# A change to a kernel

A Trainium2 kernel in Tile for eight cores. Each change is traced through the code before it is run; then its result is given, and at the end why.

## The inputs

From the reference program:

~~~python
kernel_name = 'mk_xattn_ffn_d1_seqx_r8_e52e14'
~~~

The reference program's inputs, by name, type and shape, before any split over the cores:

~~~text
x: bfloat16 [32, 56, 128]
ctx_1024: bfloat16 [32, 1500, 128]
L0_xattn_Wq: bfloat16 [128, 128]
L0_xattn_Wk: bfloat16 [128, 128]
L0_xattn_Wv: bfloat16 [128, 128]
L0_xattn_gru_wih: bfloat16 [384, 128]
L0_xattn_gru_whh: bfloat16 [384, 128]
L0_xattn_gru_bih: bfloat16 [384]
L0_xattn_gru_bhh: bfloat16 [384]
L0_xattn_slot_norm_w: bfloat16 [128]
L0_xattn_input_norm_w: bfloat16 [128]
L0_ffn_router_w: bfloat16 [8, 128]
L0_ffn_w1: bfloat16 [8, 512, 128]
L0_ffn_w2: bfloat16 [8, 128, 512]
~~~

## The kernel

This version passes the check below.

~~~python
import concourse.bass as bass
from concourse import mybir
from concourse.masks import make_identity
dt = mybir.dt
AF = mybir.ActivationFunctionType
AL = mybir.AluOpType
AX = mybir.AxisListType
BF = dt.bfloat16
F32 = dt.float32
D = 128
NB = 4
K = 56
T = 2 * K
MP = 125
C = 12
E = 8
H = 512
SCALE = D ** -0.5
def input_shard_spec():
    sh = ("core_a", "core_b", "hbm")
    return {"x": (sh, None, None), "ctx_1024": (sh, None, None)}
def kernel(tc, ins, outs):
    nc = tc.nc
    x, ctx = ins["x"], ins["ctx_1024"]
    Wq, Wk, Wv = ins["L0_xattn_Wq"], ins["L0_xattn_Wk"], ins["L0_xattn_Wv"]
    wih, whh = ins["L0_xattn_gru_wih"], ins["L0_xattn_gru_whh"]
    bih, bhh = ins["L0_xattn_gru_bih"], ins["L0_xattn_gru_bhh"]
    w_s, w_i = ins["L0_xattn_slot_norm_w"], ins["L0_xattn_input_norm_w"]
    rw, w1, w2 = ins["L0_ffn_router_w"], ins["L0_ffn_w1"], ins["L0_ffn_w2"]
    with (
        tc.sbuf_pool(name="sb", bufs=1) as sb,
        tc.sbuf_pool(name="wk", bufs=2) as wk,
        tc.tile_pool(name="ps", bufs=1, space=bass.MemoryType.PSUM) as ps,
    ):
        def sc_tile():
            return ps.tile([128, 2, 512], F32, name="sc", tag="sc", bufs=2)
        def sm_tile():
            return ps.tile([128, 512], F32, name="sm", tag="sm", bufs=2)
        xt = [sb.tile([T, D], BF, name=f"xt{g}") for g in range(2)]
        P = sb.tile([128, NB, C, D], BF, name="P")
        Pn = sb.tile([128, NB, C, D], BF, name="Pn")
        PT = [sb.tile([D, C, 128], BF, name=f"PT{b}") for b in range(NB)]
        wqk = sb.tile([D, 3, D], BF, name="wqk")
        wg = sb.tile([D, 6, D], BF, name="wg")
        bmat = sb.tile([128, D], BF, name="bmat")
        wcol = sb.tile([D, 2], BF, name="wcol")
        rwn = sb.tile([128, D], BF, name="rwn")
        w1T = sb.tile([D, E * H], BF, name="w1T")
        w2T = sb.tile([128, 4, E * D], BF, name="w2T")
        nc.gpsimd.memset(bmat[:], 0.0)
        nc.gpsimd.memset(rwn[:], 0.0)
        for g in range(2):
            nc.sync.dma_start(out=xt[g][:], in_=x[2 * g:2 * g + 2].rearrange("b k d -> (b k) d"))
        def load_ctx(b):
            nc.sync.dma_start(out=P[:MP, b], in_=ctx[b].rearrange("(p c) d -> p c d", c=C))
        load_ctx(0)
        for i, w in enumerate((Wq, Wk, Wv)):
            nc.scalar.dma_start(out=wqk[:, i], in_=w[:, :])
        nc.scalar.dma_start(out=wcol[:, 0:1], in_=w_s.rearrange("(d o) -> d o", o=1))
        nc.scalar.dma_start(out=wcol[:, 1:2], in_=w_i.rearrange("(d o) -> d o", o=1))
        load_ctx(1)
        nc.scalar.dma_start(out=wg[:, 0:3], in_=wih.rearrange("(g o) d -> o g d", g=3))
        nc.scalar.dma_start(out=wg[:, 3:6], in_=whh.rearrange("(g o) d -> o g d", g=3))
        nc.scalar.dma_start(out=bmat[0:3, :], in_=bih.rearrange("(g d) -> g d", g=3))
        nc.scalar.dma_start(out=bmat[3:6, :], in_=bhh.rearrange("(g d) -> g d", g=3))
        load_ctx(2)
        load_ctx(3)
        nc.scalar.dma_start(out=rwn[:E, :], in_=rw[:, :])
        nc.sync.dma_start_transpose(out=w1T[:], in_=w1.rearrange("e h d -> (e h) d"))
        nc.sync.dma_start_transpose(out=w2T[:], in_=w2.rearrange("e d h -> (e d) h"))
        ident = sb.tile([128, 128], BF, name="ident")
        make_identity(nc, ident[:])
        ones = sb.tile([128, 128], BF, name="ones")
        nc.vector.memset(ones[:], 1.0)
        eps = sb.tile([128, 1], F32, name="eps")
        nc.vector.memset(eps[:], 1e-6)
        nhalf = sb.tile([128, 16], F32, name="nhalf")
        nc.gpsimd.memset(nhalf[:], -0.5)
        for b in range(NB):
            nc.gpsimd.memset(PT[b][:, :, MP:128], 0.0)
        nc.scalar.preload_act_table_set("natural_log_exp_and_others")
        wcf = sb.tile([D, 3], F32, name="wcf")
        nc.vector.tensor_copy(wcf[:, 0:2], wcol[:])
        nc.vector.tensor_scalar(wcf[:, 2:3], wcol[:, 1:2], SCALE, None, AL.mult)
        selc = sb.tile([128, 4], BF, name="selc")
        nc.vector.tensor_tensor(selc[:, 0:2], ident[:, 0:2], ident[:, 3:5], AL.add)
        nc.vector.tensor_scalar(selc[:, 2:3], ident[:, 5:6], 0.5, None, AL.mult)
        nc.vector.tensor_copy(selc[:, 3:4], ident[:, 2:3])
        sel = sb.tile([128, 4, T], BF, name="sel")
        nc.vector.tensor_copy(sel[:], selc[:].unsqueeze(2).broadcast_to([128, 4, T]))
        t = sm_tile()
        nc.tensor.matmul(t[:, :D], lhsT=wqk[:, 0], rhs=wqk[:, 1], start=True, stop=True)
        Mw = sb.tile([D, D], BF, name="Mw")
        nc.vector.tensor_scalar(Mw[:], t[:, :D], wcf[:, 0:1], None, AL.mult)
        tw = ps.tile([128, 6, D], BF, name="tw", tag="acc", bufs=1)
        for i in range(6):
            nc.tensor.transpose(tw[:, i], wg[:, i], ident[:])
        wihT = sb.tile([D, 3, D], BF, name="wihT")
        whhT = sb.tile([D, 3, D], BF, name="whhT")
        nc.vector.tensor_copy(wihT[:], tw[:, 0:3])
        nc.vector.tensor_copy(whhT[:, 0:2], tw[:, 3:5])
        nc.vector.tensor_scalar(whhT[:, 2], tw[:, 5], 0.5, None, AL.mult)
        t = sm_tile()
        nc.tensor.matmul(t[:, :3 * D], lhsT=wqk[:, 2], rhs=wihT[:].rearrange("p a b -> p (a b)"), start=True, stop=True)
        wx = sb.tile([D, 3, D], BF, name="wx")
        nc.vector.tensor_scalar(wx[:].rearrange("p a b -> p (a b)"), t[:, :3 * D], wcf[:, 1:2], None, AL.mult)
        def prep_ctx(b):
            ss = wk.tile([128, C], F32, name="ss", tag="ss")
            for c in range(C):
                junk = wk.tile([128, D], BF, name="junk", tag="junk")
                if c % 2:
                    nc.vector.tensor_tensor_reduce(out=junk[:MP], in0=P[:MP, b, c], in1=P[:MP, b, c], op0=AL.mult, op1=AL.add, scale=1.0, scalar=0.0, accum_out=ss[:MP, c:c + 1])
                else:
                    nc.scalar.activation(junk[:MP], P[:MP, b, c], AF.Square, accum_out=ss[:MP, c:c + 1])
            ls = wk.tile([128, C], F32, name="ls", tag="ls")
            rs = wk.tile([128, C], F32, name="rs", tag="rs")
            nc.scalar.activation(ls[:MP], ss[:MP], AF.Ln, scale=1.0 / D, bias=eps[:MP])
            nc.scalar.activation(rs[:MP], ls[:MP], AF.Exp, scale=-0.5)
            nc.vector.tensor_tensor(Pn[:MP, b], P[:MP, b], rs[:MP].unsqueeze(2).broadcast_to([MP, C, D]), AL.mult)
            for h in range(2):
                tp = ps.tile([128, 6, 128], BF, name="tp", tag="sc", bufs=2)
                for c in range(6):
                    nc.tensor.transpose(tp[:, c, :MP], Pn[:MP, b, h * 6 + c], ident[:MP, :MP])
                if h:
                    nc.scalar.copy(PT[b][:, h * 6:h * 6 + 6, :MP], tp[:, :, :MP])
                else:
                    nc.vector.tensor_copy(PT[b][:, h * 6:h * 6 + 6, :MP], tp[:, :, :MP])
        def layernorm(src, out, tagp):
            st = wk.tile([T, 6], F32, name="st", tag="st")
            mv = wk.tile([T, 2], F32, name="mv", tag="mv")
            nc.vector.bn_stats(out=st[:], in_=src)
            nc.vector.bn_aggr(out=mv[:], in_=st[:])
            ve = wk.tile([T, 1], F32, name="ve", tag="ve")
            nc.vector.tensor_scalar(ve[:], mv[:, 1:2], 1e-5, None, AL.add)
            rd = wk.tile([T, 1], F32, name="rd", tag="rd")
            nc.gpsimd.tensor_tensor(rd[:], ve[:], nhalf[:T, 0:1], AL.pow)
            nc.vector.tensor_scalar(out, src, mv[:, 0:1], rd[:], AL.subtract, AL.mult)
        hb = [None, None]
        def init_h(g):
            h0 = wk.tile([T, D], BF, name="h0", tag="h0")
            layernorm(xt[g][:], h0[:], "x")
            tp = ps.tile([128, T], BF, name="tph", tag="sm", bufs=2)
            nc.tensor.transpose(tp[:], h0[:], ident[:T, :T])
            hb[g] = wk.tile([D, T], BF, name="hb", tag=f"hb{g}")
            nc.vector.tensor_copy(hb[g][:], tp[:])
        def bcast(col):
            t = sm_tile()
            nc.tensor.matmul(t[:, :T], lhsT=col.broadcast_to([T, 128]), rhs=ident[:T, :T], start=True, stop=True)
            return t
        def make_u(g):
            sq = wk.tile([D, T], BF, name="sq", tag="sq")
            nc.vector.tensor_tensor(sq[:], hb[g][:], hb[g][:], AL.mult)
            t = sm_tile()
            nc.tensor.matmul(t[:, :T], lhsT=Mw[:], rhs=hb[g][:], start=True, stop=True)
            ur = wk.tile([D, T], F32, name="ur", tag="ur")
            nc.scalar.activation(ur[:], t[:, :T], AF.Copy, scale=wcf[:, 2:3])
            t2 = sm_tile()
            nc.tensor.matmul(t2[:T, 0:1], lhsT=sq[:], rhs=ones[:, 0:1], start=True, stop=True)
            ms = wk.tile([T, 1], F32, name="ms", tag="ms")
            nc.vector.tensor_scalar(ms[:], t2[:T, 0:1], 1.0 / D, 1e-6, AL.mult, AL.add)
            rc = wk.tile([T, 1], BF, name="rc", tag="rc")
            nc.gpsimd.tensor_tensor(rc[:], ms[:], nhalf[:T, 0:1], AL.pow)
            rb = bcast(rc[:])
            u = wk.tile([D, T], BF, name="u", tag=f"u{g}")
            nc.vector.tensor_tensor(u[:], ur[:], rb[:, :T], AL.mult)
            return u
        def attn(g, u):
            e = wk.tile([128, 2, K, C], BF, name="e", tag=f"e{g}")
            acc = ps.tile([128, 512], F32, name="acc", tag="acc", bufs=1)
            for j in range(2):
                b = 2 * g + j
                sc = sc_tile()
                for c in range(C):
                    nc.tensor.matmul(sc[:, c // 6, (c % 6) * K:(c % 6 + 1) * K], lhsT=PT[b][:, c], rhs=u[:, j * K:(j + 1) * K], start=True, stop=True)
                nc.scalar.activation(e[:, j].rearrange("p k (h c) -> p h c k", h=2), sc[:, :, :6 * K].rearrange("p h (c k) -> p h c k", c=6), AF.Exp)
                S = wk.tile([128, C], F32, name="S", tag="S")
                nc.vector.reduce_sum(out=S[:], in_=e[:, j].rearrange("p k c -> p c k"), axis=AX.X)
                R = wk.tile([128, C], BF, name="R", tag="R")
                with nc.allow_low_precision(reason="softmax weights are bf16"):
                    nc.vector.reciprocal(out=R[:], in_=S[:])
                nc.vector.tensor_tensor(e[:, j], e[:, j], R[:].unsqueeze(1).broadcast_to([128, K, C]), AL.mult)
            ef = e[:].rearrange("p b k c -> p (b k) c")
            s1 = sm_tile()
            for c in range(C):
                nc.tensor.matmul(s1[:T, 0:1], lhsT=ef[:MP, :, c], rhs=ones[:MP, 0:1], start=c == 0, stop=c == C - 1)
            for j in range(2):
                for c in range(C):
                    nc.tensor.matmul(acc[:, j * K:(j + 1) * K], lhsT=Pn[:MP, 2 * g + j, c], rhs=e[:MP, j, :, c], start=c == 0, stop=c == C - 1)
            sv = wk.tile([T, 1], F32, name="sv", tag="sv")
            nc.vector.tensor_scalar(sv[:], s1[:T, 0:1], 1e-6, None, AL.add)
            ri = wk.tile([T, 1], BF, name="ri", tag="ri")
            with nc.allow_low_precision(reason="attention row scale is bf16"):
                nc.vector.reciprocal(out=ri[:], in_=sv[:])
            rb = bcast(ri[:])
            ub = wk.tile([D, T], F32, name="ub", tag="ub")
            nc.scalar.copy(ub[:], acc[:, :T])
            un = wk.tile([D, T], BF, name="un", tag="un")
            nc.vector.tensor_tensor(un[:], ub[:], rb[:, :T], AL.mult)
            return un
        def gru(g, un):
            G = ps.tile([128, 512], F32, name="G", tag="gru", bufs=1)
            nc.tensor.matmul(G[:, :4 * T], lhsT=bmat[:], rhs=sel[:].rearrange("p a b -> p (a b)"), start=True, stop=False, skip_group_check=True)
            for i in range(3):
                nc.tensor.matmul(G[:, i * T:(i + 1) * T], lhsT=whhT[:, i], rhs=hb[g][:], start=False, stop=False, skip_group_check=True)
            for i, r in ((0, 0), (1, 1), (2, 3)):
                nc.tensor.matmul(G[:, r * T:(r + 1) * T], lhsT=wx[:, i], rhs=un[:], start=False, stop=i == 2, skip_group_check=True)
            tz = wk.tile([D, 2, T], F32, name="tz", tag="tz")
            nc.scalar.activation(tz[:].rearrange("p a b -> p (a b)"), G[:, :2 * T], AF.Tanh, scale=0.5)
            m = wk.tile([D, T], F32, name="m", tag="m")
            nc.vector.scalar_tensor_tensor(m[:], tz[:, 0], 1.0, G[:, 2 * T:3 * T], AL.add, AL.mult)
            m2 = wk.tile([D, T], F32, name="m2", tag="m2")
            nc.vector.tensor_tensor(m2[:], m[:], G[:, 3 * T:4 * T], AL.add)
            n = wk.tile([D, T], F32, name="n", tag="n")
            nc.scalar.activation(n[:], m2[:], AF.Tanh)
            dd = wk.tile([D, T], F32, name="dd", tag="dd")
            nc.vector.tensor_tensor(dd[:], hb[g][:], n[:], AL.subtract)
            ee = wk.tile([D, T], F32, name="ee", tag="ee")
            nc.vector.scalar_tensor_tensor(ee[:], tz[:, 1], 1.0, dd[:], AL.add, AL.mult)
            hb[g] = wk.tile([D, T], BF, name="hb", tag=f"hb{g}")
            nc.vector.scalar_tensor_tensor(hb[g][:], ee[:], 0.5, n[:], AL.mult, AL.add)
        rwT = sb.tile([D, E], BF, name="rwT")
        xn = sb.tile([D, 2, T], BF, name="xn")
        xr = [sb.tile([T, D], F32, name=f"xr{g}") for g in range(2)]
        gate = [sb.tile([T, E], F32, name=f"gate{g}") for g in range(2)]
        def pre_ffn(g):
            tp = ps.tile([T, 128], BF, name="tpo", tag="sm", bufs=2)
            nc.tensor.transpose(tp[:], hb[g][:], ident[:])
            nc.vector.tensor_tensor(xr[g][:], tp[:], xt[g][:], AL.add)
            y = wk.tile([T, D], BF, name="y", tag="y")
            layernorm(xr[g][:], y[:], "y")
            tq = ps.tile([128, T], BF, name="tq", tag="sm", bufs=2)
            nc.tensor.transpose(tq[:], y[:], ident[:T, :T])
            nc.vector.tensor_copy(xn[:, g], tq[:])
            lg = sm_tile()
            nc.tensor.matmul(lg[:T, :E], lhsT=xn[:, g], rhs=rwT[:], start=True, stop=True)
            l = wk.tile([T, E], F32, name="l", tag="l")
            nc.vector.tensor_copy(l[:], lg[:T, :E])
            m8 = wk.tile([T, 8], F32, name="m8", tag="m8")
            nc.vector.max(out=m8[:], in_=l[:])
            nm = wk.tile([T, 1], F32, name="nm", tag="nm")
            nc.vector.tensor_scalar(nm[:], m8[:, 0:1], -1.0, None, AL.mult)
            ex = wk.tile([T, E], F32, name="ex", tag="ex")
            es = wk.tile([T, 1], F32, name="es", tag="es")
            nc.scalar.activation(ex[:], l[:], AF.Exp, bias=nm[:], accum_out=es[:])
            ri = wk.tile([T, 1], F32, name="ri2", tag="ri2")
            nc.vector.reciprocal(out=ri[:], in_=es[:])
            mk = wk.tile([T, E], F32, name="mk", tag="mk")
            nc.vector.tensor_scalar(mk[:], l[:], m8[:, 1:2], ri[:], AL.is_ge, AL.mult)
            nc.vector.tensor_tensor(gate[g][:], ex[:], mk[:], AL.mult)
        for g in range(2):
            init_h(g)
        us = [make_u(0), make_u(1)]
        for b in range(NB):
            prep_ctx(b)
        tr = ps.tile([128, 128], BF, name="tr", tag="sm", bufs=2)
        nc.tensor.transpose(tr[:], rwn[:], ident[:])
        nc.vector.tensor_copy(rwT[:], tr[:, :E])
        for it in range(3):
            for g in range(2):
                un = attn(g, us[g])
                gru(g, un)
                if it < 2:
                    us[g] = make_u(g)
        for g in range(2):
            pre_ffn(g)
        hT = sb.tile([128, E, 4, 2 * T], BF, name="hT")
        for e in range(E):
            hp = sc_tile()
            for q in range(4):
                nc.tensor.matmul(hp[:, q // 2, (q % 2) * 2 * T:(q % 2 + 1) * 2 * T], lhsT=w1T[:, e * H + q * 128:e * H + (q + 1) * 128], rhs=xn[:].rearrange("p a b -> p (a b)"), start=True, stop=True)
            nc.scalar.activation(hT[:, e].rearrange("p (h q) t -> p h (q t)", h=2), hp[:, :, :4 * T], AF.Gelu)
            for g in range(2):
                yp = sm_tile()
                for q in range(4):
                    nc.tensor.matmul(yp[:T, :D], lhsT=hT[:, e, q, g * T:(g + 1) * T], rhs=w2T[:, q, e * D:(e + 1) * D], start=q == 0, stop=q == 3)
                nc.vector.scalar_tensor_tensor(xr[g][:], yp[:T, :D], gate[g][:, e:e + 1], xr[g][:], AL.mult, AL.add)
        mine = sb.tile([T, 2, D], BF, name="mine")
        every = sb.tile([T, 8, 2 * D], BF, name="every")
        for g in range(2):
            nc.vector.tensor_copy(mine[:, g], xr[g][:])
        with tc.collective(replica_groups=[list(range(8))], shared_outs=[every[:]], sems=1) as cc:
            (recv,) = cc.sems
            cc.remote_dma_broadcast_einops(every[:], mine[:].rearrange("p a b -> p (a b)"), remote_sem=recv, repeat="R p f -> S p R f")
            cc.wait_inc(recv, 16, acquire=[every[:]])
        o = outs[0].rearrange("(r g j) k d -> (j k) r g d", r=8, g=2)
        ev = every[:].rearrange("p r (g d) -> p r g d", g=2)
        for g in range(2):
            nc.sync.dma_start(out=o[:, :, g], in_=ev[:, :, g])
~~~

## The check

Each version is built for the chip and then run in the instruction-level simulator with its race detector on. The run must end, and the outputs must be finite and agree with the reference within bounds. A version can fail by a data race, a semaphore race, a deadlock, NaN or inf, wrong values, a read of memory that it has not written, or a refusal by the build. The simulator fills memory that was never written with NaN and refuses most reads of bytes that still belong to an earlier tile. Tile gives a tile its slot at its first write; tiles of one tag take their slots in the order in which the code first writes them, while other ready work may be reordered; a deadlock over slots is found when the kernel is built. The race detector takes semaphore waits and drains, with what follows from them, as order. Queue order serves between TensorE's matmuls and transposes, except in the row-tile case below; on another engine it does not order a compute instruction's write after an earlier compute instruction's read, whatever the distance. It also counts as data races, when nothing orders them, two engines on one PSUM bank and 32-partition quadrant, reads included; two matmuls from different row tiles of one tiling mode into one bank and quadrant; and two Pool instructions in which different Q7 cores both read or both write the same 16 partitions, the cores being counted from each operand's start partition. A wait on an engine's compute instruction covers its earlier compute instructions. Most reads of SBUF or PSUM bytes last written under another tensor's name are refused, padding included.

## Change 1, to the kernel above

~~~diff
--- before.py
+++ after.py
@@ -1,3 +1,4 @@
+import heapq
 import concourse.bass as bass
 from concourse import mybir
 from concourse.masks import make_identity
@@ -34,9 +35,11 @@
     ):
         def sc_tile():
             return ps.tile([128, 2, 512], F32, name="sc", tag="sc", bufs=2)
-        def sm_tile():
-            return ps.tile([128, 512], F32, name="sm", tag="sm", bufs=2)
-        xt = [sb.tile([T, D], BF, name=f"xt{g}") for g in range(2)]
+        def sm_tile(g):
+            return ps.tile([128, 512], F32, name="sm", tag=f"sm{g}", bufs=2)
+        def smb_tile(g, w):
+            return ps.tile([128, w], BF, name="smb", tag=f"sm{g}", bufs=2)
+        xt = sb.tile([T, 2, D], BF, name="xt")
         P = sb.tile([128, NB, C, D], BF, name="P")
         Pn = sb.tile([128, NB, C, D], BF, name="Pn")
         PT = [sb.tile([D, C, 128], BF, name=f"PT{b}") for b in range(NB)]
@@ -47,237 +50,355 @@
         rwn = sb.tile([128, D], BF, name="rwn")
         w1T = sb.tile([D, E * H], BF, name="w1T")
         w2T = sb.tile([128, 4, E * D], BF, name="w2T")
-        nc.gpsimd.memset(bmat[:], 0.0)
-        nc.gpsimd.memset(rwn[:], 0.0)
-        for g in range(2):
-            nc.sync.dma_start(out=xt[g][:], in_=x[2 * g:2 * g + 2].rearrange("b k d -> (b k) d"))
         def load_ctx(b):
             nc.sync.dma_start(out=P[:MP, b], in_=ctx[b].rearrange("(p c) d -> p c d", c=C))
         load_ctx(0)
-        for i, w in enumerate((Wq, Wk, Wv)):
-            nc.scalar.dma_start(out=wqk[:, i], in_=w[:, :])
-        nc.scalar.dma_start(out=wcol[:, 0:1], in_=w_s.rearrange("(d o) -> d o", o=1))
-        nc.scalar.dma_start(out=wcol[:, 1:2], in_=w_i.rearrange("(d o) -> d o", o=1))
+        nc.sync.dma_start(out=xt[:], in_=x.rearrange("(g j) k d -> (j k) g d", g=2))
         load_ctx(1)
-        nc.scalar.dma_start(out=wg[:, 0:3], in_=wih.rearrange("(g o) d -> o g d", g=3))
-        nc.scalar.dma_start(out=wg[:, 3:6], in_=whh.rearrange("(g o) d -> o g d", g=3))
-        nc.scalar.dma_start(out=bmat[0:3, :], in_=bih.rearrange("(g d) -> g d", g=3))
-        nc.scalar.dma_start(out=bmat[3:6, :], in_=bhh.rearrange("(g d) -> g d", g=3))
+        nc.sync.dma_start(out=wqk[:, 0], in_=Wq[:, :])
+        nc.sync.dma_start(out=wqk[:, 1], in_=Wk[:, :])
         load_ctx(2)
         load_ctx(3)
-        nc.scalar.dma_start(out=rwn[:E, :], in_=rw[:, :])
+        nc.sync.dma_start(out=wg[:, 0:3], in_=wih.rearrange("(g o) d -> o g d", g=3))
+        nc.sync.dma_start(out=wg[:, 3:6], in_=whh.rearrange("(g o) d -> o g d", g=3))
         nc.sync.dma_start_transpose(out=w1T[:], in_=w1.rearrange("e h d -> (e h) d"))
         nc.sync.dma_start_transpose(out=w2T[:], in_=w2.rearrange("e d h -> (e d) h"))
+        nhalf = sb.tile([128, 1], F32, name="nhalf")
+        nc.gpsimd.memset(nhalf[:], -0.5)
         ident = sb.tile([128, 128], BF, name="ident")
         make_identity(nc, ident[:])
+        nc.gpsimd.dma_start(out=wcol[:, 0:1], in_=w_s.rearrange("(d o) -> d o", o=1))
+        nc.gpsimd.dma_start(out=wcol[:, 1:2], in_=w_i.rearrange("(d o) -> d o", o=1))
+        nc.gpsimd.dma_start(out=wqk[:, 2], in_=Wv[:, :])
+        nc.vector.memset(bmat[:], 0.0)
+        nc.vector.memset(rwn[:], 0.0)
+        nc.gpsimd.dma_start(out=bmat[0:3, :], in_=bih.rearrange("(g d) -> g d", g=3))
+        nc.gpsimd.dma_start(out=bmat[3:6, :], in_=bhh.rearrange("(g d) -> g d", g=3))
+        nc.gpsimd.dma_start(out=rwn[:E, :], in_=rw[:, :])
         ones = sb.tile([128, 128], BF, name="ones")
         nc.vector.memset(ones[:], 1.0)
         eps = sb.tile([128, 1], F32, name="eps")
         nc.vector.memset(eps[:], 1e-6)
-        nhalf = sb.tile([128, 16], F32, name="nhalf")
-        nc.gpsimd.memset(nhalf[:], -0.5)
         for b in range(NB):
-            nc.gpsimd.memset(PT[b][:, :, MP:128], 0.0)
+            nc.vector.memset(PT[b][:, :, MP:128], 0.0)
         nc.scalar.preload_act_table_set("natural_log_exp_and_others")
+        identf = sb.tile([128, 128], F32, name="identf")
+        selc = sb.tile([128, 4], BF, name="selc")
+        sel = sb.tile([128, 4, T], BF, name="sel")
         wcf = sb.tile([D, 3], F32, name="wcf")
-        nc.vector.tensor_copy(wcf[:, 0:2], wcol[:])
-        nc.vector.tensor_scalar(wcf[:, 2:3], wcol[:, 1:2], SCALE, None, AL.mult)
-        selc = sb.tile([128, 4], BF, name="selc")
-        nc.vector.tensor_tensor(selc[:, 0:2], ident[:, 0:2], ident[:, 3:5], AL.add)
-        nc.vector.tensor_scalar(selc[:, 2:3], ident[:, 5:6], 0.5, None, AL.mult)
-        nc.vector.tensor_copy(selc[:, 3:4], ident[:, 2:3])
-        sel = sb.tile([128, 4, T], BF, name="sel")
-        nc.vector.tensor_copy(sel[:], selc[:].unsqueeze(2).broadcast_to([128, 4, T]))
-        t = sm_tile()
-        nc.tensor.matmul(t[:, :D], lhsT=wqk[:, 0], rhs=wqk[:, 1], start=True, stop=True)
         Mw = sb.tile([D, D], BF, name="Mw")
-        nc.vector.tensor_scalar(Mw[:], t[:, :D], wcf[:, 0:1], None, AL.mult)
-        tw = ps.tile([128, 6, D], BF, name="tw", tag="acc", bufs=1)
-        for i in range(6):
-            nc.tensor.transpose(tw[:, i], wg[:, i], ident[:])
         wihT = sb.tile([D, 3, D], BF, name="wihT")
         whhT = sb.tile([D, 3, D], BF, name="whhT")
-        nc.vector.tensor_copy(wihT[:], tw[:, 0:3])
-        nc.vector.tensor_copy(whhT[:, 0:2], tw[:, 3:5])
-        nc.vector.tensor_scalar(whhT[:, 2], tw[:, 5], 0.5, None, AL.mult)
-        t = sm_tile()
-        nc.tensor.matmul(t[:, :3 * D], lhsT=wqk[:, 2], rhs=wihT[:].rearrange("p a b -> p (a b)"), start=True, stop=True)
         wx = sb.tile([D, 3, D], BF, name="wx")
-        nc.vector.tensor_scalar(wx[:].rearrange("p a b -> p (a b)"), t[:, :3 * D], wcf[:, 1:2], None, AL.mult)
+        rwT = sb.tile([D, E], F32, name="rwT")
+        def fold_qk():
+            nc.vector.tensor_copy(wcf[:, 0:2], wcol[:])
+            nc.vector.tensor_scalar(wcf[:, 2:3], wcol[:, 1:2], SCALE, None, AL.mult)
+            t = sm_tile(0)
+            nc.tensor.matmul(t[:, :D], lhsT=wqk[:, 0], rhs=wqk[:, 1], start=True, stop=True)
+            nc.vector.tensor_scalar(Mw[:], t[:, :D], wcf[:, 0:1], None, AL.mult)
+        def fold_gru():
+            nc.vector.tensor_tensor(selc[:, 0:2], ident[:, 0:2], ident[:, 3:5], AL.add)
+            nc.vector.tensor_scalar(selc[:, 2:3], ident[:, 5:6], 0.5, None, AL.mult)
+            nc.vector.tensor_copy(selc[:, 3:4], ident[:, 2:3])
+            nc.gpsimd.tensor_copy(sel[:], selc[:].unsqueeze(2).broadcast_to([128, 4, T]))
+            nc.gpsimd.tensor_copy(identf[:], ident[:])
+            yield 0.2
+            tw = smb_tile(1, 6 * D)
+            for i in range(6):
+                nc.tensor.transpose(tw[:, i * D:(i + 1) * D], wg[:, i], ident[:])
+            yield 0.7
+            nc.scalar.copy(wihT[:].rearrange("p a b -> p (a b)"), tw[:, 0:3 * D])
+            nc.vector.tensor_copy(whhT[:, 0:2].rearrange("p a b -> p (a b)"), tw[:, 3 * D:5 * D])
+            nc.vector.tensor_scalar(whhT[:, 2], tw[:, 5 * D:6 * D], 0.5, None, AL.mult)
+            yield 0.5
+            t = sm_tile(1)
+            nc.tensor.matmul(t[:, :3 * D], lhsT=wqk[:, 2], rhs=wihT[:].rearrange("p a b -> p (a b)"), start=True, stop=True)
+            nc.vector.tensor_scalar(wx[:].rearrange("p a b -> p (a b)"), t[:, :3 * D], wcf[:, 1:2], None, AL.mult)
+            yield 0.5
+            tr = smb_tile(1, 128)
+            nc.tensor.transpose(tr[:], rwn[:], ident[:])
+            nc.vector.tensor_copy(rwT[:], tr[:, :E])
+            traced.add("gru")
         def prep_ctx(b):
+            sq = wk.tile([128, C, D], BF, name="sqc", tag="sqc")
+            if b == 0:
+                nc.vector.tensor_tensor(sq[:MP, :6], P[:MP, b, :6], P[:MP, b, :6], AL.mult)
+                nc.scalar.activation(sq[:MP, 6:], P[:MP, b, 6:], AF.Square)
+            else:
+                nc.scalar.activation(sq[:MP], P[:MP, b], AF.Square)
+            yield 1.0
+            sst = sm_tile(b // 2)
+            ssp = sst[:MP, :96].rearrange("p (c d) -> p c d", c=C)
+            for i in range(16):
+                nc.tensor.matmul(ssp, lhsT=ident[:MP, :MP], rhs=sq[:MP, :, i * 8:(i + 1) * 8], start=i == 0, stop=i == 15)
+            yield 1.0
             ss = wk.tile([128, C], F32, name="ss", tag="ss")
-            for c in range(C):
-                junk = wk.tile([128, D], BF, name="junk", tag="junk")
-                if c % 2:
-                    nc.vector.tensor_tensor_reduce(out=junk[:MP], in0=P[:MP, b, c], in1=P[:MP, b, c], op0=AL.mult, op1=AL.add, scale=1.0, scalar=0.0, accum_out=ss[:MP, c:c + 1])
-                else:
-                    nc.scalar.activation(junk[:MP], P[:MP, b, c], AF.Square, accum_out=ss[:MP, c:c + 1])
+            nc.vector.reduce_sum(out=ss[:MP], in_=ssp, axis=AX.X)
             ls = wk.tile([128, C], F32, name="ls", tag="ls")
-            rs = wk.tile([128, C], F32, name="rs", tag="rs")
+            rs = wk.tile([128, C, 2], BF, name="rs", tag="rs")
             nc.scalar.activation(ls[:MP], ss[:MP], AF.Ln, scale=1.0 / D, bias=eps[:MP])
-            nc.scalar.activation(rs[:MP], ls[:MP], AF.Exp, scale=-0.5)
-            nc.vector.tensor_tensor(Pn[:MP, b], P[:MP, b], rs[:MP].unsqueeze(2).broadcast_to([MP, C, D]), AL.mult)
+            nc.scalar.activation(rs[:MP], ls[:MP].unsqueeze(2).broadcast_to([MP, C, 2]), AF.Exp, scale=-0.5)
+            yield 0.6
+            nc.vector.tensor_tensor(
+                Pn[:MP, b].rearrange("p c (d t) -> p c d t", t=2),
+                P[:MP, b].rearrange("p c (d t) -> p c d t", t=2),
+                rs[:MP].unsqueeze(2).broadcast_to([MP, C, D // 2, 2]), AL.mult)
+            yield 0.9
             for h in range(2):
                 tp = ps.tile([128, 6, 128], BF, name="tp", tag="sc", bufs=2)
                 for c in range(6):
                     nc.tensor.transpose(tp[:, c, :MP], Pn[:MP, b, h * 6 + c], ident[:MP, :MP])
+                yield 0.6
                 if h:
                     nc.scalar.copy(PT[b][:, h * 6:h * 6 + 6, :MP], tp[:, :, :MP])
                 else:
                     nc.vector.tensor_copy(PT[b][:, h * 6:h * 6 + 6, :MP], tp[:, :, :MP])
-        def layernorm(src, out, tagp):
-            st = wk.tile([T, 6], F32, name="st", tag="st")
-            mv = wk.tile([T, 2], F32, name="mv", tag="mv")
+            traced.add(f"ctx{b}")
+        traced = set()
+        def after(name):
+            while name not in traced:
+                yield 0.1
+        def layernorm(g, src, out):
+            st = wk.tile([T, 6], F32, name="st", tag=f"st{g}")
+            mv = wk.tile([T, 2], F32, name="mv", tag=f"mv{g}")
             nc.vector.bn_stats(out=st[:], in_=src)
             nc.vector.bn_aggr(out=mv[:], in_=st[:])
-            ve = wk.tile([T, 1], F32, name="ve", tag="ve")
+            ve = wk.tile([T, 1], F32, name="ve", tag=f"ve{g}")
             nc.vector.tensor_scalar(ve[:], mv[:, 1:2], 1e-5, None, AL.add)
-            rd = wk.tile([T, 1], F32, name="rd", tag="rd")
+            yield 0.4
+            rd = wk.tile([T, 1], F32, name="rd", tag=f"rd{g}")
             nc.gpsimd.tensor_tensor(rd[:], ve[:], nhalf[:T, 0:1], AL.pow)
+            yield 0.6
             nc.vector.tensor_scalar(out, src, mv[:, 0:1], rd[:], AL.subtract, AL.mult)
+            yield 0.2
         hb = [None, None]
+        hf = [None, None]
+        us = [None, None]
         def init_h(g):
-            h0 = wk.tile([T, D], BF, name="h0", tag="h0")
-            layernorm(xt[g][:], h0[:], "x")
-            tp = ps.tile([128, T], BF, name="tph", tag="sm", bufs=2)
+            h0 = wk.tile([T, D], BF, name="h0", tag=f"h0{g}")
+            yield from layernorm(g, xt[:, g], h0[:])
+            tp = smb_tile(g, T)
             nc.tensor.transpose(tp[:], h0[:], ident[:T, :T])
             hb[g] = wk.tile([D, T], BF, name="hb", tag=f"hb{g}")
             nc.vector.tensor_copy(hb[g][:], tp[:])
-        def bcast(col):
-            t = sm_tile()
+            hf[g] = hb[g]
+            yield 0.4
+            traced.add(f"h{g}")
+        def bcast(g, col):
+            t = sm_tile(g)
             nc.tensor.matmul(t[:, :T], lhsT=col.broadcast_to([T, 128]), rhs=ident[:T, :T], start=True, stop=True)
             return t
         def make_u(g):
-            sq = wk.tile([D, T], BF, name="sq", tag="sq")
+            sq = wk.tile([D, T], BF, name="sq", tag=f"sq{g}")
             nc.vector.tensor_tensor(sq[:], hb[g][:], hb[g][:], AL.mult)
-            t = sm_tile()
+            t = sm_tile(g)
             nc.tensor.matmul(t[:, :T], lhsT=Mw[:], rhs=hb[g][:], start=True, stop=True)
-            ur = wk.tile([D, T], F32, name="ur", tag="ur")
+            ur = wk.tile([D, T], F32, name="ur", tag=f"ur{g}")
             nc.scalar.activation(ur[:], t[:, :T], AF.Copy, scale=wcf[:, 2:3])
-            t2 = sm_tile()
+            yield 0.2
+            t2 = sm_tile(g)
             nc.tensor.matmul(t2[:T, 0:1], lhsT=sq[:], rhs=ones[:, 0:1], start=True, stop=True)
-            ms = wk.tile([T, 1], F32, name="ms", tag="ms")
+            ms = wk.tile([T, 1], F32, name="ms", tag=f"ms{g}")
             nc.vector.tensor_scalar(ms[:], t2[:T, 0:1], 1.0 / D, 1e-6, AL.mult, AL.add)
-            rc = wk.tile([T, 1], BF, name="rc", tag="rc")
+            yield 0.3
+            rc = wk.tile([T, 1], BF, name="rc", tag=f"rc{g}")
             nc.gpsimd.tensor_tensor(rc[:], ms[:], nhalf[:T, 0:1], AL.pow)
-            rb = bcast(rc[:])
+            yield 0.6
+            rb = bcast(g, rc[:])
             u = wk.tile([D, T], BF, name="u", tag=f"u{g}")
             nc.vector.tensor_tensor(u[:], ur[:], rb[:, :T], AL.mult)
-            return u
-        def attn(g, u):
+            us[g] = u
+            yield 0.4
+        Sall = sb.tile([128, 12, C], F32, name="Sall")
+        def attn(g, it):
+            u = us[g]
             e = wk.tile([128, 2, K, C], BF, name="e", tag=f"e{g}")
-            acc = ps.tile([128, 512], F32, name="acc", tag="acc", bufs=1)
-            for j in range(2):
-                b = 2 * g + j
+            scs = []
+            yield from after(f"ctx{2 * g}")
+            yield from after(f"ctx{2 * g + 1}")
+            def scores(j):
                 sc = sc_tile()
+                scs.append(sc)
                 for c in range(C):
-                    nc.tensor.matmul(sc[:, c // 6, (c % 6) * K:(c % 6 + 1) * K], lhsT=PT[b][:, c], rhs=u[:, j * K:(j + 1) * K], start=True, stop=True)
-                nc.scalar.activation(e[:, j].rearrange("p k (h c) -> p h c k", h=2), sc[:, :, :6 * K].rearrange("p h (c k) -> p h c k", c=6), AF.Exp)
-                S = wk.tile([128, C], F32, name="S", tag="S")
-                nc.vector.reduce_sum(out=S[:], in_=e[:, j].rearrange("p k c -> p c k"), axis=AX.X)
-                R = wk.tile([128, C], BF, name="R", tag="R")
+                    nc.tensor.matmul(sc[:, c // 6, (c % 6) * K:(c % 6 + 1) * K], lhsT=PT[2 * g + j][:, c], rhs=u[:, j * K:(j + 1) * K], start=True, stop=True)
+            def expo(j):
+                nc.scalar.activation(e[:, j].rearrange("p k (h c) -> p h c k", h=2), scs[j][:, :, :6 * K].rearrange("p h (c k) -> p h c k", c=6), AF.Exp)
+            def ksum(j):
+                ef = e[:, j].rearrange("p k c -> p (k c)")
+                for i in range(8):
+                    nc.tensor.matmul(scs[j][:, 0, 400:484], lhsT=ident[:], rhs=ef[:, i * 84:(i + 1) * 84], start=i == 0, stop=i == 7)
+            def norm(j):
+                S = Sall[:, it * 4 + g * 2 + j]
+                nc.vector.reduce_sum(out=S, in_=scs[j][:, 0, 400:484].rearrange("p (k c) -> p c k", c=C), axis=AX.X)
+                R = wk.tile([128, C], BF, name="R", tag=f"R{g}")
                 with nc.allow_low_precision(reason="softmax weights are bf16"):
-                    nc.vector.reciprocal(out=R[:], in_=S[:])
+                    nc.vector.reciprocal(out=R[:], in_=S)
                 nc.vector.tensor_tensor(e[:, j], e[:, j], R[:].unsqueeze(1).broadcast_to([128, K, C]), AL.mult)
+            scores(0)
+            yield 0.6
+            expo(0)
+            scores(1)
+            yield 0.6
+            expo(1)
+            ksum(0)
+            yield 0.6
+            norm(0)
+            ksum(1)
+            yield 0.8
+            norm(1)
+            yield 0.4
+            acc = sm_tile(g)
+            for c in range(C):
+                nc.tensor.matmul(acc[:, 0:K], lhsT=Pn[:MP, 2 * g, c], rhs=e[:MP, 0, :, c], start=c == 0, stop=c == C - 1)
+            yield 0.5
             ef = e[:].rearrange("p b k c -> p (b k) c")
-            s1 = sm_tile()
+            s1 = sm_tile(g)
             for c in range(C):
                 nc.tensor.matmul(s1[:T, 0:1], lhsT=ef[:MP, :, c], rhs=ones[:MP, 0:1], start=c == 0, stop=c == C - 1)
-            for j in range(2):
-                for c in range(C):
-                    nc.tensor.matmul(acc[:, j * K:(j + 1) * K], lhsT=Pn[:MP, 2 * g + j, c], rhs=e[:MP, j, :, c], start=c == 0, stop=c == C - 1)
-            sv = wk.tile([T, 1], F32, name="sv", tag="sv")
+            for c in range(C):
+                nc.tensor.matmul(acc[:, K:T], lhsT=Pn[:MP, 2 * g + 1, c], rhs=e[:MP, 1, :, c], start=c == 0, stop=c == C - 1)
+            yield 0.4
+            sv = wk.tile([T, 1], F32, name="sv", tag=f"sv{g}")
             nc.vector.tensor_scalar(sv[:], s1[:T, 0:1], 1e-6, None, AL.add)
-            ri = wk.tile([T, 1], BF, name="ri", tag="ri")
+            ri = wk.tile([T, 1], BF, name="ri", tag=f"ri{g}")
             with nc.allow_low_precision(reason="attention row scale is bf16"):
                 nc.vector.reciprocal(out=ri[:], in_=sv[:])
-            rb = bcast(ri[:])
-            ub = wk.tile([D, T], F32, name="ub", tag="ub")
+            yield 0.3
+            rb = bcast(g, ri[:])
+            ub = wk.tile([D, T], F32, name="ub", tag=f"ub{g}")
             nc.scalar.copy(ub[:], acc[:, :T])
-            un = wk.tile([D, T], BF, name="un", tag="un")
+            yield 0.3
+            un = wk.tile([D, T], BF, name="un", tag=f"un{g}")
             nc.vector.tensor_tensor(un[:], ub[:], rb[:, :T], AL.mult)
-            return un
-        def gru(g, un):
-            G = ps.tile([128, 512], F32, name="G", tag="gru", bufs=1)
+            yield 0.3
+            yield from after("gru")
+            G = sm_tile(g)
             nc.tensor.matmul(G[:, :4 * T], lhsT=bmat[:], rhs=sel[:].rearrange("p a b -> p (a b)"), start=True, stop=False, skip_group_check=True)
             for i in range(3):
                 nc.tensor.matmul(G[:, i * T:(i + 1) * T], lhsT=whhT[:, i], rhs=hb[g][:], start=False, stop=False, skip_group_check=True)
             for i, r in ((0, 0), (1, 1), (2, 3)):
                 nc.tensor.matmul(G[:, r * T:(r + 1) * T], lhsT=wx[:, i], rhs=un[:], start=False, stop=i == 2, skip_group_check=True)
-            tz = wk.tile([D, 2, T], F32, name="tz", tag="tz")
+            yield 0.4
+            tz = wk.tile([D, 2, T], F32, name="tz", tag=f"tz{g}")
             nc.scalar.activation(tz[:].rearrange("p a b -> p (a b)"), G[:, :2 * T], AF.Tanh, scale=0.5)
-            m = wk.tile([D, T], F32, name="m", tag="m")
+            yield 0.3
+            m = wk.tile([D, T], F32, name="m", tag=f"m{g}")
             nc.vector.scalar_tensor_tensor(m[:], tz[:, 0], 1.0, G[:, 2 * T:3 * T], AL.add, AL.mult)
-            m2 = wk.tile([D, T], F32, name="m2", tag="m2")
+            m2 = wk.tile([D, T], F32, name="m2", tag=f"m2{g}")
             nc.vector.tensor_tensor(m2[:], m[:], G[:, 3 * T:4 * T], AL.add)
-            n = wk.tile([D, T], F32, name="n", tag="n")
+            z = wk.tile([D, T], F32, name="z", tag=f"z{g}")
+            nc.gpsimd.tensor_scalar(z[:], tz[:, 1], 0.5, 0.5, AL.mult, AL.add)
+            zh = wk.tile([D, T], F32, name="zh", tag=f"zh{g}")
+            nc.gpsimd.tensor_tensor(zh[:], z[:], hf[g][:], AL.mult)
+            yield 0.5
+            n = wk.tile([D, T], F32, name="n", tag=f"n{g}")
             nc.scalar.activation(n[:], m2[:], AF.Tanh)
-            dd = wk.tile([D, T], F32, name="dd", tag="dd")
-            nc.vector.tensor_tensor(dd[:], hb[g][:], n[:], AL.subtract)
-            ee = wk.tile([D, T], F32, name="ee", tag="ee")
-            nc.vector.scalar_tensor_tensor(ee[:], tz[:, 1], 1.0, dd[:], AL.add, AL.mult)
+            zc = wk.tile([D, T], F32, name="zc", tag=f"zc{g}")
+            nc.vector.tensor_scalar(zc[:], tz[:, 1], -0.5, 0.5, AL.mult, AL.add)
+            yield 0.3
+            zn = wk.tile([D, T], F32, name="zn", tag=f"zn{g}")
+            nc.vector.tensor_tensor(zn[:], zc[:], n[:], AL.mult)
             hb[g] = wk.tile([D, T], BF, name="hb", tag=f"hb{g}")
-            nc.vector.scalar_tensor_tensor(hb[g][:], ee[:], 0.5, n[:], AL.mult, AL.add)
-        rwT = sb.tile([D, E], BF, name="rwT")
-        xn = sb.tile([D, 2, T], BF, name="xn")
+            nc.vector.tensor_tensor(hb[g][:], zn[:], zh[:], AL.add)
+            yield 0.4
+            if it < 2:
+                yield from make_u(g)
+                hf[g] = wk.tile([D, T], F32, name="hf", tag=f"hf{g}")
+                nc.gpsimd.tensor_tensor(hf[g][:], zn[:], zh[:], AL.add)
+        xn = [sb.tile([D, T], BF, name=f"xn{g}") for g in range(2)]
         xr = [sb.tile([T, D], F32, name=f"xr{g}") for g in range(2)]
         gate = [sb.tile([T, E], F32, name=f"gate{g}") for g in range(2)]
-        def pre_ffn(g):
-            tp = ps.tile([T, 128], BF, name="tpo", tag="sm", bufs=2)
-            nc.tensor.transpose(tp[:], hb[g][:], ident[:])
-            nc.vector.tensor_tensor(xr[g][:], tp[:], xt[g][:], AL.add)
-            y = wk.tile([T, D], BF, name="y", tag="y")
-            layernorm(xr[g][:], y[:], "y")
-            tq = ps.tile([128, T], BF, name="tq", tag="sm", bufs=2)
-            nc.tensor.transpose(tq[:], y[:], ident[:T, :T])
-            nc.vector.tensor_copy(xn[:, g], tq[:])
-            lg = sm_tile()
-            nc.tensor.matmul(lg[:T, :E], lhsT=xn[:, g], rhs=rwT[:], start=True, stop=True)
-            l = wk.tile([T, E], F32, name="l", tag="l")
-            nc.vector.tensor_copy(l[:], lg[:T, :E])
-            m8 = wk.tile([T, 8], F32, name="m8", tag="m8")
-            nc.vector.max(out=m8[:], in_=l[:])
-            nm = wk.tile([T, 1], F32, name="nm", tag="nm")
-            nc.vector.tensor_scalar(nm[:], m8[:, 0:1], -1.0, None, AL.mult)
-            ex = wk.tile([T, E], F32, name="ex", tag="ex")
-            es = wk.tile([T, 1], F32, name="es", tag="es")
-            nc.scalar.activation(ex[:], l[:], AF.Exp, bias=nm[:], accum_out=es[:])
-            ri = wk.tile([T, 1], F32, name="ri2", tag="ri2")
-            nc.vector.reciprocal(out=ri[:], in_=es[:])
-            mk = wk.tile([T, E], F32, name="mk", tag="mk")
-            nc.vector.tensor_scalar(mk[:], l[:], m8[:, 1:2], ri[:], AL.is_ge, AL.mult)
-            nc.vector.tensor_tensor(gate[g][:], ex[:], mk[:], AL.mult)
-        for g in range(2):
-            init_h(g)
-        us = [make_u(0), make_u(1)]
-        for b in range(NB):
-            prep_ctx(b)
-        tr = ps.tile([128, 128], BF, name="tr", tag="sm", bufs=2)
-        nc.tensor.transpose(tr[:], rwn[:], ident[:])
-        nc.vector.tensor_copy(rwT[:], tr[:, :E])
-        for it in range(3):
-            for g in range(2):
-                un = attn(g, us[g])
-                gru(g, un)
-                if it < 2:
-                    us[g] = make_u(g)
-        for g in range(2):
-            pre_ffn(g)
-        hT = sb.tile([128, E, 4, 2 * T], BF, name="hT")
-        for e in range(E):
-            hp = sc_tile()
-            for q in range(4):
-                nc.tensor.matmul(hp[:, q // 2, (q % 2) * 2 * T:(q % 2 + 1) * 2 * T], lhsT=w1T[:, e * H + q * 128:e * H + (q + 1) * 128], rhs=xn[:].rearrange("p a b -> p (a b)"), start=True, stop=True)
-            nc.scalar.activation(hT[:, e].rearrange("p (h q) t -> p h (q t)", h=2), hp[:, :, :4 * T], AF.Gelu)
-            for g in range(2):
-                yp = sm_tile()
-                for q in range(4):
-                    nc.tensor.matmul(yp[:T, :D], lhsT=hT[:, e, q, g * T:(g + 1) * T], rhs=w2T[:, q, e * D:(e + 1) * D], start=q == 0, stop=q == 3)
-                nc.vector.scalar_tensor_tensor(xr[g][:], yp[:T, :D], gate[g][:, e:e + 1], xr[g][:], AL.mult, AL.add)
         mine = sb.tile([T, 2, D], BF, name="mine")
         every = sb.tile([T, 8, 2 * D], BF, name="every")
-        for g in range(2):
-            nc.vector.tensor_copy(mine[:, g], xr[g][:])
+        def ffn(g):
+            tp = smb_tile(g, 128)
+            nc.tensor.transpose(tp[:T, :], hb[g][:], ident[:])
+            nc.vector.tensor_tensor(xr[g][:], tp[:T, :], xt[:, g], AL.add)
+            yield 0.4
+            y = wk.tile([T, D], F32, name="y", tag=f"y{g}")
+            yield from layernorm(g, xr[g][:], y[:])
+            tq = sm_tile(g)
+            nc.tensor.transpose(tq[:, :T], y[:], identf[:T, :T])
+            xnf = wk.tile([D, T], F32, name="xnf", tag=f"xnf{g}")
+            nc.vector.tensor_copy(xn[g][:], tq[:, :T])
+            nc.scalar.copy(xnf[:], tq[:, :T])
+            yield 0.4
+            lg = sm_tile(g)
+            nc.tensor.matmul(lg[:T, :E], lhsT=xnf[:], rhs=rwT[:], start=True, stop=True)
+            hT = sb.tile([128, E, 4, T], BF, name="hT", tag=f"hT{g}")
+            def up(p):
+                hp = sc_tile()
+                for e2 in range(2):
+                    e = 2 * p + e2
+                    for q in range(4):
+                        nc.tensor.matmul(hp[:, e2, q * T:(q + 1) * T], lhsT=w1T[:, e * H + q * 128:e * H + (q + 1) * 128], rhs=xn[g][:], start=True, stop=True)
+                nc.scalar.activation(hT[:, 2 * p:2 * p + 2].rearrange("p h q t -> p h (q t)"), hp[:, :, :4 * T], AF.Gelu)
+            def down(p):
+                yp = sm_tile(g)
+                for e2 in range(2):
+                    e = 2 * p + e2
+                    for q in range(4):
+                        nc.tensor.matmul(yp[:T, e2 * D:(e2 + 1) * D], lhsT=hT[:, e, q], rhs=w2T[:, q, e * D:(e + 1) * D], start=q == 0, stop=q == 3)
+                for e2 in range(2):
+                    e = 2 * p + e2
+                    dst = mine[:, g] if e == E - 1 else xr[g][:]
+                    nc.vector.scalar_tensor_tensor(dst, yp[:T, e2 * D:(e2 + 1) * D], gate[g][:, e:e + 1], xr[g][:], AL.mult, AL.add)
+            up(0)
+            yield 0.4
+            l = wk.tile([T, E], F32, name="l", tag=f"l{g}")
+            nc.vector.tensor_copy(l[:], lg[:T, :E])
+            m8 = wk.tile([T, 8], F32, name="m8", tag=f"m8{g}")
+            nc.vector.max(out=m8[:], in_=l[:])
+            hm = wk.tile([T, 1], F32, name="hm", tag=f"hm{g}")
+            nc.vector.tensor_scalar(hm[:], m8[:, 0:1], -0.5, None, AL.mult)
+            th = wk.tile([T, E], F32, name="th", tag=f"th{g}")
+            nc.scalar.activation(th[:], l[:], AF.Tanh, scale=0.5, bias=hm[:])
+            yield 0.4
+            up(1)
+            dn = wk.tile([T, E], F32, name="dn", tag=f"dn{g}")
+            nc.vector.tensor_scalar(dn[:], th[:], -1.0, 1.0, AL.mult, AL.add)
+            nc.vector.reciprocal(out=dn[:], in_=dn[:])
+            ex = wk.tile([T, E], F32, name="ex", tag=f"ex{g}")
+            nc.vector.scalar_tensor_tensor(ex[:], th[:], 1.0, dn[:], AL.add, AL.mult)
+            es = wk.tile([T, 1], F32, name="es", tag=f"es{g}")
+            nc.vector.reduce_sum(out=es[:], in_=ex[:], axis=AX.X)
+            nc.vector.reciprocal(out=es[:], in_=es[:])
+            mk = wk.tile([T, E], F32, name="mk", tag=f"mk{g}")
+            nc.vector.tensor_scalar(mk[:], l[:], m8[:, 1:2], es[:], AL.is_ge, AL.mult)
+            nc.vector.tensor_tensor(gate[g][:], ex[:], mk[:], AL.mult)
+            yield 0.4
+            for p in range(4):
+                down(p)
+                if p + 2 < 4:
+                    up(p + 2)
+                yield 0.9
+        def weights():
+            fold_qk()
+            traced.add("qk")
+            yield 1.0
+            yield from fold_gru()
+        def pair(g):
+            yield from after("qk")
+            yield from after(f"h{g}")
+            yield from make_u(g)
+            for it in range(3):
+                yield from attn(g, it)
+            yield from ffn(g)
+        def merge(streams):
+            heap = [(t, i, s) for i, (t, s) in enumerate(streams)]
+            heapq.heapify(heap)
+            while heap:
+                t, i, s = heapq.heappop(heap)
+                try:
+                    heapq.heappush(heap, (t + next(s), i, s))
+                except StopIteration:
+                    pass
+        merge([
+            (2.0, init_h(0)), (2.1, init_h(1)), (5.0, weights()),
+            (3.0, prep_ctx(0)), (4.5, prep_ctx(1)), (6.5, prep_ctx(2)), (8.5, prep_ctx(3)),
+            (7.0, pair(0)), (12.5, pair(1)),
+        ])
         with tc.collective(replica_groups=[list(range(8))], shared_outs=[every[:]], sems=1) as cc:
             (recv,) = cc.sems
             cc.remote_dma_broadcast_einops(every[:], mine[:].rearrange("p a b -> p (a b)"), remote_sem=recv, repeat="R p f -> S p R f")
~~~

### Trace

1. The hunks, in order.
 - `heapq` is imported.
 - `sm_tile(g)` and `smb_tile(g, w)` split tag `sm` into `sm0`/`sm1` with bufs=2 each. Tags `acc` and `gru` disappear. `xt` becomes one `[T, 2, D]` tile.
 - Loads move between the sync and gpsimd queues. Some memsets move from Pool to Vector. `nhalf` becomes `[128, 1]`.
 - Weight folding becomes `fold_qk` and the generator `fold_gru`. `identf` is new and `rwT` becomes F32.
 - `prep_ctx` forms sums of squares through PE into `sst`, with bf16 pairs in `rs`.
 - `layernorm`, `init_h`, `make_u`, `attn` (now with the GRU inside) and `ffn` become generators with per-g tags. The k sums go through PE into columns 400:484 of the score tile.
 - The GRU blend uses `z`, `zh`, `zc`, `zn`, `hf`. The router runs in F32 with an exponential built from Tanh.
 - `up`/`down` handle one g and two experts at a time. `merge` sets the tracing order. `mine` is written by the last expert.

2. PSUM space. `sc` takes 2 slots of 2 banks, which is 4. `sm0` and `sm1` take 2 banks each, which is 4. The total is 8, exactly the eight 2 KiB banks. The largest `smb_tile` is 6·128 bf16 = 1536 B, and `hp[:, e2]` uses 4·112 = 448 fp32 columns. Everything fits.

3. SBUF growth. `P` and `Pn` take 12288 B each, the four `PT` tiles 12288 B together, `w1T` and `w2T` 8192 B each, and the two `hT` tiles 7168 B each, the same 14336 B as before. The added `sqc` is 6144 B, and about a dozen 448-byte temporaries exist for two g and two buffers. The sum is far below the limit.

4. Loads. `x.rearrange("(g j) k d -> (j k) g d", g=2)` has j stride K·D and k stride D, so (j k) is one stride of D over 112 rows. `xt[:, g]` equals the old `xt[g]`. The `bmat` and `rwn` DMAs follow Vector memsets of the same tiles, an overlap that Tile tracks. No cast appears: the earlier code loaded these tensors into BF tiles from the scalar queue, and the Trainium skill's DMA page ties casting to GpSimd issue, so the sources are already bf16.

5. Merge order. Does a stream read a Python value or tile before it is traced? `init_h(0)` runs at 2.0, 2.4, 3.0, 3.2 and marks `h0` near 3.6. `weights` at 5.0 traces `fold_qk`; `fold_gru` follows at 6.0, 6.2, 6.9, 7.4 and 7.9. `prep_ctx(0)` ends near 7.7, the second near 9.2, the third near 11.2, the fourth near 13.2. `pair(0)` starts at 7.0 after `qk` and `h0`, and `attn` polls `ctx0` and `ctx1` with `after`. `after("gru")` guards `sel`, `wx` and `whhT`, and its mark comes after `rwT`. Every mark is added by a stream that waits for none, so the polling ends. Heap ties resolve on the distinct `i`.

6. Sum of squares. Sixteen matmuls with `ident[:MP, :MP]` add `sq[:MP, :, i*8:(i+1)*8]`, shape 125×12×8, into 96 columns. Trips i=0, 7 and 15 cover d 0:8, 56:64 and 120:128. `reduce_sum` over 8 finishes the 128. Only i=0 has start. The read `[:MP, :96]` is exactly what was written.

7. `rs` is `[MP, C, 2]`, with the Exp input broadcast over 2. In the multiply, `rs` is viewed with free steps 2, 0, 1 and counts 12, 64, 2: three free dims, with t=2 adjacent. Element d·2+t receives rs[c, t], and both t hold the same value. Is a bf16 scale too coarse? It is about 0.2–0.4 % per token, comparable to the bf16 `rc` and `R` already used; no branching rests on it except through the final state. A small numeric risk remains.

8. Score tiles. Scores fill bank 0 columns 0:336 and bank 1 likewise. `ksum(j)` writes bank 0 columns 400:484 with start on i=0. By the Trainium skill's PSUM page start clears bits and not data, so the scores survive. `ksum` reads `e[:, j]`, made by `expo(j)`, so the ACT read of the bank has ended. Eight blocks of 84 = 7 k × 12 c give 56 k, and the reduction over 7 gives S. `Sall` index is at most 2·4+2+1 = 11 of 12. Rows 125:128 hold exp(0)=1, since `PT` columns there are zeroed, so R is finite.

9. Deadlock over `sc`? The worst interleaving is g0 scores(0), g1 scores(0), g0 scores(1), g1 scores(1) with two slots. The third needs one of the first two released. g0's first tile is released after `expo(0)`, `ksum(0)` and the reduction in `norm(0)`. Those read `e[:, 0]` and write `Sall`; none needs scores(1). `ksum(0)` is traced after scores(1) on PE, but it is ready work and may be placed first. `e[:, 0]` and `e[:, 1]` are disjoint runs of 672 elements, so `expo(1)` does not block `ksum(0)`. `tp` and `hp` tiles need only their own copy or Gelu. No cycle forms.

10. Deadlock over `sm{g}`? In `attn` the order is `acc`, `s1`, `rb`, `G`. `s1` frees at `sv`; `acc` frees at `ub`, needing only Pn and e; `rb` needs `ri`, from `s1`; `G` needs `un`, from `rb`. Each release depends on earlier tiles only. An inserted `sst`, `tw` or `tr` is released by its own readers. In `ffn`, `lg` is held across `up(0)` but frees at `l`, before any `yp`. Closed.

11. `acc[:, K:T]` starts a second group in the same bank after the first has stopped. Could the scheduler open it early and clear the first's bits? The first needs `norm(0)`, the second `norm(1)`, and trace order places all twelve of the first earlier on the same engine; `s1` lies between, in another bank. No line makes the second ready first.

12. GRU algebra. z = 0.5·tz+0.5, zc = 0.5−0.5·tz, h = zc·n + z·h, equal to the old n + 0.5(1+tz)(h−n). `hf` starts as the bf16 `hb` and later is the F32 sum. `zn` and `zh` have two buffers and are last read by `hf`, before the next iteration's writes in trace order. The Pool operands are all SBUF and start at partition 0, so no two Q7 cores meet on 16 partitions. `z` to `zh` on Pool is a dependency that Tile tracks.

13. `ffn`. The F32 transpose of `y` writes an F32 PSUM tile, matching dtypes, with `identf` F32. Vector and ScalarE both read `tq`; Tile serialises one bank between two engines. `lg` multiplies F32 by F32. th = tanh((l−max)/2) gives (1+th)/(1−th) = exp(l−max), with 1−th in [1, 2), so no division by zero. `m8` and `es` are both F32 pointer scalars. `gate` is written before `down(0)`.

14. `up` trips p=0, 1 precede `down`; then `down(0)`, `up(2)`, `down(1)`, `up(3)`, `down(2)`, `down(3)`, so each `hT` slice is written before use. `down` puts two finished groups in one bank; the second start clears bits only. e=7 writes `mine[:, g]`, both halves before the collective.

15. Quadrant and row-tile hazards: contractions are 112, 125 or 128 rows, so no two row tiles occur, and Vector's SBUF inputs start at partition 0.

16. No fault was found. The riskiest new access is the pair of `sc` tiles held across yields, closed by `norm` reading only `scs[j][:, 0, 400:484]` into `Sall`. The residue is scheduler behaviour over those slots and bf16 rounding in `rs` and `sq`. The forecast is a pass.

Verdict before the run: it passes the check (chance of passing: 80 in 100).

### Result

The version passed the check.

## Why change 1 passed

A near version read memory that it had not written, or went out of bounds:

~~~text
concourse.bass_interp.WorkerFailure: Worker process crashed during simulation: 1 (exit code 1), 2 (exit code 1), 3 (exit code 1), 4 (exit code 1), 5 (exit code 1), 6 (exit code 1), 7 (exit code 1), 8 (exit code 1)
Worker 1 raised RuntimeError: Attempt to read data for sbuf tensor PT1_107 (id: 10) accessed memory that's partially uninitialized
(The other workers' errors are in this exception's `raised`, and on stderr.)
~~~

From that version to this one:

~~~diff
--- before.py
+++ after.py
@@ -120,4 +120,5 @@
             nc.tensor.transpose(tr[:], rwn[:], ident[:])
             nc.vector.tensor_copy(rwT[:], tr[:, :E])
+            traced.add("gru")
         def prep_ctx(b):
             sq = wk.tile([128, C, D], BF, name="sqc", tag="sqc")
@@ -154,4 +155,9 @@
                 else:
                     nc.vector.tensor_copy(PT[b][:, h * 6:h * 6 + 6, :MP], tp[:, :, :MP])
+            traced.add(f"ctx{b}")
+        traced = set()
+        def after(name):
+            while name not in traced:
+                yield 0.1
         def layernorm(g, src, out):
             st = wk.tile([T, 6], F32, name="st", tag=f"st{g}")
@@ -179,4 +185,5 @@
             hf[g] = hb[g]
             yield 0.4
+            traced.add(f"h{g}")
         def bcast(g, col):
             t = sm_tile(g)
@@ -209,4 +216,6 @@
             e = wk.tile([128, 2, K, C], BF, name="e", tag=f"e{g}")
             scs = []
+            yield from after(f"ctx{2 * g}")
+            yield from after(f"ctx{2 * g + 1}")
             def scores(j):
                 sc = sc_tile()
@@ -264,4 +273,5 @@
             nc.vector.tensor_tensor(un[:], ub[:], rb[:, :T], AL.mult)
             yield 0.3
+            yield from after("gru")
             G = sm_tile(g)
             nc.tensor.matmul(G[:, :4 * T], lhsT=bmat[:], rhs=sel[:].rearrange("p a b -> p (a b)"), start=True, stop=False, skip_group_check=True)
@@ -366,7 +376,10 @@
         def weights():
             fold_qk()
+            traced.add("qk")
             yield 1.0
             yield from fold_gru()
         def pair(g):
+            yield from after("qk")
+            yield from after(f"h{g}")
             yield from make_u(g)
             for it in range(3):
~~~

`merge` decides the order in which instructions are traced, and Tile draws a read-after-write dependency only on a write traced before the read (the Tile model: access history). The easiest break is `scores(1)` of g=0, which reads all twelve chunks of `PT[1]`.

By the printed yields, `prep_ctx(1)` starts at 4.5. It traces its h=0 copy at 8.6 and its h=1 copy, chunks 6 to 11, at 9.2.

`pair(0)` starts at 7.0, and `make_u` yields 0.2+0.3+0.6+0.4, so `attn` begins at 8.5. In the near version `scores(0)` was traced there and `scores(1)` at 9.1, 0.1 before the h=1 copy. Those matmuls had no dependency on it, which fits "sbuf tensor PT1_107 ... partially uninitialized": the memset columns and the first half have writers traced earlier, the second half has none.

Here `yield from after(f"ctx{2 * g + 1}")` holds `attn` until `traced.add(f"ctx{b}")`, which follows the last copy. By the same sums the other gates find their marks set: `h0` at 3.6, `qk` at 5.0, `ctx0` at 7.7, `gru` at 7.9. For g=1, `ctx3` is set at 13.2, before `attn` at 14.0. The starting kernel traced every `prep_ctx(b)` before its attention loop.

On a chip. No chip run of this version is shown, and a pass in the simulator leaves that open.

The trace in hindsight. The forecast was right. Step 5 decided it: it found that `attn` polls `ctx0` and `ctx1`, and its end time of 9.2 for the second context recounts correctly. It did not compute `attn`'s own 8.5, nor the 9.1 at which ungated `scores(1)` would be traced, so it did not see that the `ctx1` gate is the one that bites; step 16 ranked the `sc` slots as riskier instead.

Step 1 is false in "Loads move between the sync and gpsimd queues": the moved loads left `nc.scalar`, for `nc.sync` or `nc.gpsimd`. 

The pass settles, for this build and simulator, the doubts that step 16 left open, over scheduling on the `sc` slots and bf16 rounding in `rs` and `sq`; it agrees with steps 9 to 11, which had found no deadlock and no early second group.

To carry over. When straight-line tracing is replaced by interleaved generators with estimated delays, add up the delays for each tile's last writer and first reader, and require an explicit gate wherever the reader could be traced first.
